# A change to a kernel

A Trainium2 kernel in raw Bass. Each change is traced through the code before it is run; then its result is given, and at the end why.

## The inputs

The reference program's inputs, by name, type and shape:

~~~text
x: float32 [2, 512, 128]
ctx_768: float32 [2, 154, 96]
L0_xattn_Wq: float32 [128, 128]
L0_xattn_bq: float32 [128]
L0_xattn_Wk: float32 [96, 128]
L0_xattn_bk: float32 [128]
L0_xattn_Wv: float32 [96, 128]
L0_xattn_bv: float32 [128]
L0_xattn_Wo: float32 [128, 128]
L0_xattn_bo: float32 [128]
L0_ffn_w_gate: int32 [384, 128]
L0_ffn_w_up: int32 [384, 128]
L0_ffn_w_down: int32 [128, 384]
L1_xattn_W_d2v: float32 [128, 96]
L1_xattn_b_d2v: float32 [128]
L1_xattn_W_img: float32 [128, 128]
L1_xattn_b_img: float32 [128]
L1_xattn_W_txt: float32 [128, 128]
L1_xattn_b_txt: float32 [128]
L1_xattn_W_att0: float32 [64, 128]
L1_xattn_b_att0: float32 [64]
L1_xattn_W_att1: float32 [64, 128]
L1_xattn_b_att1: float32 [64]
L1_xattn_W_f1: float32 [512, 256]
L1_xattn_b_f1: float32 [512]
L1_xattn_W_f2: float32 [128, 512]
L1_xattn_b_f2: float32 [128]
L1_ffn_sim_matrix: float32 [128, 16]
L1_ffn_gates: float32 [16]
L1_ffn_q_proj: float32 [16, 128, 128]
L1_ffn_k_proj: float32 [16, 128, 128]
L1_ffn_v_proj: float32 [16, 128, 128]
L1_ffn_o_proj: float32 [16, 128, 128]
~~~

## The kernel

This version passes the check below. Parts that the changes do not touch are left out, as marked.

~~~python
from contextlib import ExitStack
import concourse.bass as bass
from concourse import mybir
F32 = mybir.dt.float32
BF16 = mybir.dt.bfloat16
I32 = mybir.dt.int32
ALU = mybir.AluOpType
ACT = mybir.ActivationFunctionType
AX = mybir.AxisListType
EPS_LN = 1e-5
CLAMP = 10000.0
MAGIC = 12582912.0
NEG = -1.0e30
R = 128
def build(nc, x, ctx_kv, Wq, bq, Wk, bk, Wv, bv, Wo, bo, w_gate, w_up, w_down,
          W_d2v, b_d2v, W_img, b_img, W_txt, b_txt, W_att0, b_att0, W_att1, b_att1,
          W_f1, b_f1, W_f2, b_f2, sim_matrix, gates, q_proj, k_proj, v_proj, o_proj, out):
    B, T, C = x.shape
    NK, CK = ctx_kv.shape[1:]
    NT = B * T // R
    TB = T // R
    H = 16
    D = C // H
    HG = 4
    NG = H // HG
    NS = 4
    KM = R
    KT = NK - KM
    KP = 32
    KW = KM + KP
    HC = w_gate.shape[0] // R
    FC = W_f1.shape[0] // R
    E = sim_matrix.shape[1]
    HA = W_att0.shape[0]
    NC = B * NK
    SC0 = float(D) ** -0.5
    SC1 = float(C) ** -0.5
    with ExitStack() as stack:
        def sb(name, shape, dt=F32):
            return stack.enter_context(nc.sbuf_tensor(name, shape, dt))
        sems = {}
        def S(name):
            if name not in sems:
                sems[name] = stack.enter_context(nc.semaphore(name))
            return sems[name]
        PS = stack.enter_context(nc.psum_tensor("PS", [R, 8, 512], F32))
        def bank(k, n=512, off=0, rows=R):
            return PS[0:rows, k, off:off + n]
        ident = sb("ident", [R, R])
        identb = sb("identb", [R, R], BF16)
# ... lines 51 to 55 left out
        X = sb("X", [R, NT, C])
        XN = sb("XN", [R, NT, C])
        XNT = sb("XNT", [R, NT * R])
        XB = sb("XB", [R, NT, C])
# ... lines 60 to 63 left out
        CM = sb("CM", [R, B, CK])
        CT = sb("CT", [KT, B, CK])
        ctxT = sb("ctxT", [CK, B, NK])
        ctxTail = sb("ctxTail", [CK, B, HG, KP])
        Wq_s = sb("Wq_s", [R, C])
        Wk_s = sb("Wk_s", [CK, C])
        Wv_s = sb("Wv_s", [CK, C])
        Wo_s = sb("Wo_s", [R, C])
        cols = sb("cols", [R, 8])
        bfc = sb("bfc", [R, FC])
        rows_b = sb("rows_b", [R, 3, C])
        QT = sb("QT", [R, NT * R])
        KTs = sb("KTs", [R, B, NK])
        KBD = sb("KBD", [R, B, H, NK])
        VM = sb("VM", [R, B, H, D + 1])
        VT = sb("VT", [R, B, NG, HG, D + 1])
        SCL = sb("SCL", [R, NS, HG, NK])
        mx = sb("mx", [R, NS, HG])
        P0 = sb("P0", [R, 2, HG * KW])
        PT0 = sb("PT0", [R, 2, (HG + 1) * R])
        rec0 = sb("rec0", [R, H])
        ON = sb("ON", [R, H, D])
        OT = sb("OT", [R, R])
        WGi = sb("WGi", [R, 3, HC, C], I32)
        WGf = sb("WGf", [R, 3, HC, C])
        WGT = sb("WGT", [R, 3, HC, R])
        SG = sb("SG", [R, 2, T])
        HH = sb("HH", [R, HC, T])
        WL = [sb("WL0", [R, CK]), sb("WL1", [R, C]), sb("WL2", [R, C]), sb("WL3", [R, C]), sb("WL4", [R, C]),
              sb("WL5", [R, FC * 2 * C]), sb("WL6", [R, FC * R])]
        WQb = [sb(f"WQb{j}", list(WL[j].shape), BF16) for j in range(7)]
        WLt = sb("WLt", [R, FC * 2 * C], BF16)
        WQT = [sb("WQT0", [CK, R], BF16), sb("WQT1", [R, R], BF16), sb("WQT2", [R, R], BF16), sb("WQT3", [R, R], BF16),
               sb("WQT4", [R, R], BF16), sb("WQT5", [R, FC * 2, R], BF16), sb("WQT6", [R, FC, R], BF16)]
        wsum = sb("wsum", [R, 7])
        wsc = sb("wsc", [R, 7])
        wth = sb("wth", [R, 2, 7])
        amax = sb("amax", [R, 6])
        grow = sb("grow", [1, 6])
        isc = sb("isc", [R, 6])
        rinv = sb("rinv", [R, 6])
        osc = sb("osc", [R, 8])
        rounded = sb("rounded", [R, 2 * NC])
        QC = sb("QC", [CK, NC], BF16)
        VIS = sb("VIS", [R, NC])
        QV = sb("QV", [R, NC], BF16)
        IMG = sb("IMG", [R, NC])
        QI = sb("QI", [R, NC], BF16)
        KA = [sb(f"KA{l}", [R, B, NK]) for l in range(2)]
        KKm = [sb(f"KKm{l}", [R, B, R]) for l in range(2)]
        KKt = [sb(f"KKt{l}", [KT, B, R]) for l in range(2)]
        avg = sb("avg", [R, B])
        avga = sb("avga", [R, 2])
        avgr = sb("avgr", [R, B])
        QA = sb("QA", [R, B], BF16)
        f1b = sb("f1b", [R, FC, B])
        FT = sb("FT", [R, NT * R])
        RND = sb("RND", [R, NT * R])
        QX = sb("QX", [R, NT * R], BF16)
        QH = sb("QH", [R, FC, NT * R], BF16)
        HT = KBD[:, :, :, :].rearrange("p b h k -> p (b h k)")[:, 0:FC * NT * R].rearrange("p (k t) -> p k t", k=FC)
        mx1 = sb("mx1", [R, NT])
        nm1 = sb("nm1", [R, NT])
        den1 = sb("den1", [R, NT])
        rd1 = sb("rd1", [R, NT])
        P1 = SCL[:, 0:NT // HG, :, :].rearrange("p a h k -> p (a h) k")
        PM1 = QT
        PX1 = sb("PX1", [KT, NT * R])
        WE = sb("WE", [R, E, 3, C])
        OE = sb("OE", [R, E, C])
        SIM = sb("SIM", [R, E])
        SIM2 = sb("SIM2", [R, E])
        simr = sb("simr", [R, E])
        SIMN = sb("SIMN", [R, E])
# ... lines 138 to 141 left out
        LG = sb("LG", [R, NT, E])
        g1 = sb("g1", [R, NT, E])
# ... lines 144 to 149 left out
        RW = sb("RW", [R, NT, E])
        XE = sb("XE", [R, 2, T])
        free = KBD[:, :, :, :].rearrange("p b h k -> p (b h k)")
        qkT = free[:, 0:2 * NT * R].rearrange("p (m t) -> p m t", m=2)
        cmx = sb("cmx", [R, NT])
        cnm = sb("cnm", [R, NT])
        cden = sb("cden", [R, NT])
        crd = sb("crd", [R, NT])
        PC = P0[:, :, :].rearrange("p a k -> p (a k)")[:, 0:2 * T].rearrange("p (a t) -> p a t", a=2)
        PCT = PT0[:, :, :].rearrange("p a k -> p (a k)")[:, 0:2 * T].rearrange("p (a t) -> p a t", a=2)
        AOT = free[:, 2 * NT * R:3 * NT * R]
        VV = free[:, 3 * NT * R:4 * NT * R].rearrange("p (i c) -> p i c", i=NT)
        AO = XB
# ... lines 163 to 165 left out
        def _(sp):
            for b in range(B):
                sp.dma_start(X[:, b * TB:(b + 1) * TB, :], x[b].rearrange("(i p) c -> p i c", p=R)).then_inc(S("ld_x"), 16)
            sp.dma_start(CM[:, :, :], ctx_kv[:, 0:KM, :].rearrange("b p c -> p b c")).then_inc(S("ld_ctx"), 16)
            sp.dma_start(CT[:, :, :], ctx_kv[:, KM:NK, :].rearrange("b p c -> p b c")).then_inc(S("ld_ctx"), 16)
            sp.dma_start(Wq_s[:, :], Wq).then_inc(S("ld_attn"), 16)
            sp.dma_start(Wk_s[:, :], Wk).then_inc(S("ld_attn"), 16)
            sp.dma_start(Wv_s[:, :], Wv).then_inc(S("ld_attn"), 16)
            for k, v in enumerate((bq, bk)):
                sp.dma_start(cols[:, k:k + 1], v.rearrange("(p o) -> p o", o=1)).then_inc(S("ld_attn"), 16)
            sp.dma_start(rows_b[:, 0, :], bv.rearrange("(o c) -> o c", o=1).to_broadcast([R, C])).then_inc(S("ld_attn"), 16)
            sp.dma_start(Wo_s[:, :], Wo).then_inc(S("ld_wo"), 16)
            sp.dma_start(rows_b[:, 1, :], bo.rearrange("(o c) -> o c", o=1).to_broadcast([R, C])).then_inc(S("ld_wo"), 16)
            sp.dma_start(WGi[:, 0, :, :], w_gate.rearrange("(k p) c -> p k c", p=R)).then_inc(S("ld_ffn"), 16)
            sp.dma_start(WGi[:, 1, :, :], w_up.rearrange("(k p) c -> p k c", p=R)).then_inc(S("ld_ffn"), 16)
            sp.dma_start(WGi[:, 2, :, :], w_down.rearrange("p (k c) -> p k c", c=R)).then_inc(S("ld_ffn"), 16)
            for s in range(0, E, 4):
                for n in range(3):
                    sp.dma_start(WE[:, s:s + 4, n, :], we_src[n][s:s + 4].rearrange("e c h -> c e h")).then_inc(S("ld_we"), 16)
            for s in range(0, E, 4):
                sp.dma_start(OE[:, s:s + 4, :], o_proj[s:s + 4].rearrange("e c h -> c e h")).then_inc(S("ld_oe"), 16)
            for b in range(B):
                sp.wait_ge(S("out_ready"), b + 1)
                sp.dma_start(out[b].rearrange("(i p) c -> p i c", p=R), X[:, b * TB:(b + 1) * TB, :]).then_inc(S("st_out"), 16)
            sp.wait_ge(S("st_out"), 16 * B)
        @block.gpsimd
        def _(pool):
            pool.memset(ident[:, :], 0.0).then_inc(S("c0"), 1)
            pool.memset(ones[:, :], 1.0).then_inc(S("c0"), 1)
            pool.memset(headmask[:, :], 1.0).then_inc(S("c0"), 1)
            pool.memset(causal[:, :], 0.0).then_inc(S("c0"), 1)
            pool.memset(half[:, :], -0.5).then_inc(S("c0"), 1)
            pool.wait_ge(S("c0"), 5)
            pool.affine_select(out=ident[:, :], in_=ident[:, :], compare_op=ALU.not_equal, fill=1.0, base=0,
                               pattern=[[-1, R]], channel_multiplier=1).then_inc(S("c1"), 1)
            pool.affine_select(out=headmask[:, :], in_=headmask[:, :], compare_op=ALU.is_ge, fill=0.0, base=0,
                               pattern=[[-D, H]], channel_multiplier=1).then_inc(S("c1"), 1)
            pool.wait_ge(S("c1"), 2)
            pool.affine_select(out=headmask[:, :], in_=headmask[:, :], compare_op=ALU.is_ge, fill=0.0, base=D - 1,
                               pattern=[[D, H]], channel_multiplier=-1).then_inc(S("consts"), 1)
            pool.affine_select(out=causal[:, :], in_=causal[:, :], compare_op=ALU.is_ge, fill=NEG, base=0,
                               pattern=[[-1, R]], channel_multiplier=1).then_inc(S("consts"), 1)
            pool.tensor_copy(identb[:, :], ident[:, :]).then_inc(S("consts"), 1)
            pool.iota(down16[:, :], pattern=[[-1, E]], base=E, channel_multiplier=0,
                      allow_small_or_imprecise_dtypes=True).then_inc(S("consts"), 1)
            def rsqrt(dst, src, tmp, eps, ready, done, k, n):
                pool.wait_ge(ready, k)
                pool.tensor_scalar(tmp, src, 1.0, eps, ALU.mult, ALU.add).then_inc(S("p_eps"), 1)
                cnt[0] += 1
                pool.wait_ge(S("p_eps"), cnt[0])
                pool.tensor_tensor(dst, tmp, half[0:n, 0:1].to_broadcast(list(dst.shape)) if dst.shape[1] > NT else
                                   half[0:n, 0:dst.shape[1]], ALU.pow).then_inc(done, 1)
            cnt = [0]
            def ln_batch(stage, b):
                sl = slice(b * TB, (b + 1) * TB)
                rsqrt(rstd[:, sl], mv[:, sl, 1], vare[:, sl], EPS_LN, S(f"ln{stage}_var"), S(f"ln{stage}_rstd"), b + 1, R)
            def ln_rstd(stage):
                for b in range(B):
                    ln_batch(stage, b)
            pool.wait_ge(S("consts"), 4)
            ln_rstd(1)
            for n in range(NT * NG):
                pool.wait_ge(S("rowmax"), n + 1)
                pool.tensor_tensor(SCL[:, n % NS, :, :], SCL[:, n % NS, :, :], mx[:, n % NS, :].unsqueeze(2).to_broadcast([R, HG, NK]),
                                   ALU.subtract).then_inc(S("shifted"), 1)
                if n == NG * TB + 8:
                    ln_batch(2, 0)
            pool.wait_ge(S("sim_sum"), 1)
            pool.tensor_scalar(SIM2[:, :], SIM2[:, :], 1.0, 1e-12, ALU.mult, ALU.add).then_inc(S("p_sim"), 1)
            pool.wait_ge(S("p_sim"), 1)
            for k in range(0, E, NT):
                pool.tensor_tensor(simr[:, k:k + NT], SIM2[:, k:k + NT], half[:, :], ALU.pow).then_inc(S("p_sim"), 1)
            pool.wait_ge(S("p_sim"), 1 + E // NT)
            pool.tensor_tensor(SIMN[:, :], SIM[:, :], simr[:, :], ALU.mult).then_inc(S("simn"), 1)
            ln_batch(2, 1)
            ln_rstd(3)
            ln_rstd(4)
            for b in range(B):
                sl = slice(b * TB, (b + 1) * TB)
                rsqrt(rn[:, sl], ssq[:, sl], vare[:, sl], 1e-12, S("ssq"), S("rn"), TB * (b + 1), R)
        @block.scalar
        def _(act):
            for j, w in enumerate((W_d2v, W_img, W_txt, W_att0, W_att1)):
                act.dma_start(WL[j][0:w.shape[0], :], w).then_inc(S("ld_wl"), 16)
            act.dma_start(WL[5][:, :].rearrange("p (k c) -> p k c", k=FC), W_f1.rearrange("(k p) c -> p k c", p=R)).then_inc(S("ld_wl"), 16)
            act.dma_start(WL[6][:, :], W_f2).then_inc(S("ld_wl"), 16)
            for k, v in enumerate((b_d2v, b_img, b_txt)):
                act.dma_start(cols[:, 2 + k:3 + k], v.rearrange("(p o) -> p o", o=1)).then_inc(S("ld_bl"), 16)
            for k, v in enumerate((b_att0, b_att1)):
                for d in range(2):
                    act.dma_start(cols[d * HA:(d + 1) * HA, 5 + k:6 + k], v.rearrange("(p o) -> p o", o=1)).then_inc(S("ld_bl"), 16)
            with nc.allow_non_contiguous_dma(reason="a bias of 512 values, one per partition and chunk"):
                act.dma_start(bfc[:, :], b_f1.rearrange("(k p) -> p k", p=R)).then_inc(S("ld_bl"), 16)
# ... lines 259 to 300 left out
            for k in range(FC):
                act.activation(HT[:, k, :], HT[:, k, :], ACT.Copy, scale=rinv[:, 5:6], bias=MAGIC).then_inc(S("h_rnd"), 1)
            for i in range(NT):
                act.wait_ge(S("ln4_xn"), i + 1)
# ... lines 305 to 307 left out
            act.wait_ge(S("gshift"), 1)
            act.activation(g3[:, :, :], g2[:, :, :], ACT.Exp).then_inc(S("gexp"), 1)
            for b in range(B):
                act.wait_ge(S("expert"), (b + 1) * E)
                act.activation(qkT[:, 0, b * T:(b + 1) * T], bank(3 * b), ACT.Copy).then_inc(S("qkv_out"), 1)
                act.activation(VV[:, b * TB:(b + 1) * TB, :].rearrange("p i c -> p (i c)"), bank(3 * b + 2), ACT.Copy).then_inc(S("qkv_out"), 1)
                for q in range(TB):
                    n = b * TB + q
                    act.wait_ge(S("cnm"), n + 1)
                    if n >= 2:
                        act.wait_ge(S("pc_turned"), n - 1)
                    act.activation(PC[:, n % 2, 0:(q + 1) * R], bank(3 * b, (q + 1) * R), ACT.Exp, bias=cnm[:, n:n + 1],
                                   scale=SC1, accum_out=cden[:, n:n + 1]).then_inc(S("pc"), 1)
                    act.wait_ge(S("pc_turned"), n + 1)
                    if n >= 2:
                        act.wait_ge(S("cpv"), n - 1)
                    act.activation(PCT[:, n % 2, 0:(q + 1) * R], bank(3 * b + 1, (q + 1) * R), ACT.Copy).then_inc(S("pcT"), 1)
        @block.tensor
        def _(pe):
            def turn(dst, src, n=R, idn=ident):
                return pe.transpose(dst, src, idn[0:n, 0:n])
            def ln_turn(stage, banks):
                for b in range(B):
                    for i in range(TB):
                        t = b * TB + i
                        pe.wait_ge(S(f"ln{stage}_xn"), t + 1)
                        last = turn(bank(banks[b], R, i * R), XN[:, t, :])
                    last.then_inc(S(f"ln{stage}_T"), 1)
# ... lines 336 to 369 left out
            def turn_probs(n):
                pe.wait_ge(S("probs"), n + 1)
                if n >= 1:
                    pe.wait_ge(S("probsT"), n)
                for j in range(HG):
                    turn(bank(4, R, j * R), P0[:, n % 2, j * KM:(j + 1) * KM])
                turn(bank(5, R), P0[:, n % 2, HG * KM:]).then_inc(S("probs_turned"), 1)
# ... lines 377 to 389 left out
            def turn_heads(i):
                pe.wait_ge(S("on"), i + 1)
                if i >= 1:
                    pe.wait_ge(S("x1"), i)
                turn(bank(7, R), ON[:, :, :].rearrange("p h d -> p (h d)")).then_inc(S("oT_ps"), 1)
            def project(i):
                pe.wait_ge(S("oT"), i + 1)
                pe.matmul(bank(7, C, R), OT[:, :], Wo_s[:, :], start=True, stop=True).then_inc(S("attn"), 1)
# ... lines 398 to 414 left out
            def bview(k, n, off, rows=R):
                return bank(k).bitcast(BF16)[0:rows, off:off + n]
# ... lines 417 to 424 left out
            def column_turn(k):
                pe.wait_ge(S("amax"), k + 1)
                pe.transpose(bank(6, R, 0, 1), amax[:, k:k + 1], ident[:, :]).then_inc(S("mxT"), 1)
            def spread(k):
                pe.wait_ge(S("mxr"), k + 1)
                pe.matmul(bank(6, 1), ones[0:1, :], grow[0:1, k:k + 1], start=True, stop=True).then_inc(S("mxb"), 1)
            def spread_max(k):
                column_turn(k)
                spread(k)
# ... lines 434 to 534 left out
            def weights_row(m):
                b, e = m // E % 2, m % E
                if m >= 2:
                    pe.wait_ge(S("xe"), m - 1)
                for i in range(TB):
                    last = pe.transpose(bank(6 + m % 2, R, i * R), RW[:, b * TB + i, e:e + 1].to_broadcast([R, R]), ident[:, :])
                last.then_inc(S("wrow"), 1)
            def expert(m):
                ph, e = divmod(m, E)
                pe.wait_ge(S("xe"), m + 1)
                first, end = e == 0, e == E - 1
                xe = XE[:, m % 2, :]
                if ph < 2:
                    k0 = 3 * ph
                    for q in range(2):
                        pe.matmul(bank(k0 + q), WE[:, e, q, :], xe, start=first, stop=end)
                    for i in range(TB):
                        last = pe.matmul(bank(k0 + 2, C, i * R), xe[:, i * R:(i + 1) * R], WE[:, e, 2, :],
                                         start=first and i == 0, stop=end, skip_group_check=True)
                else:
                    for i in range(TB):
                        last = pe.matmul(bank(ph - 2, C, i * R), xe[:, i * R:(i + 1) * R], OE[:, e, :],
                                         start=first and i == 0, stop=end, skip_group_check=True)
                last.then_inc(S("expert"), 1)
            def causal_step(b, t):
                k0 = 3 * b
                if 2 <= t < TB + 2:
                    q = t - 2
                    n = b * TB + q
                    pe.wait_ge(S("pcT"), n + 1)
                    if q:
                        pe.wait_ge(S("ao"), n)
                    for k in range(q + 1):
                        last = pe.matmul(bank(k0 + 2, C), PCT[:, n % 2, k * R:(k + 1) * R], VV[:, b * TB + k, :], start=k == 0, stop=k == q)
                    last.then_inc(S("cpv"), 1)
                if 1 <= t < TB + 1:
                    q = t - 1
                    n = b * TB + q
                    pe.wait_ge(S("pc"), n + 1)
                    if q:
                        pe.wait_ge(S("pcT"), n)
                    for k in range(q + 1):
                        last = turn(bank(k0 + 1, R, k * R), PC[:, n % 2, k * R:(k + 1) * R])
                    last.then_inc(S("pc_turned"), 1)
                if t < TB:
                    n = b * TB + t
                    if t == 0:
                        pe.wait_ge(S("qkv_out"), 3 * (b + 1))
                    pe.matmul(bank(k0, (t + 1) * R), qkT[:, 0, n * R:(n + 1) * R], qkT[:, 1, b * T:b * T + (t + 1) * R],
                              start=True, stop=True).then_inc(S("cscore"), 1)
                if t == TB + 3:
                    pe.wait_ge(S("ao"), (b + 1) * TB)
                    for i in range(TB):
                        last = turn(bank(k0 + 1, R, i * R), AO[:, b * TB + i, :])
                    last.then_inc(S("aoT_ps"), 1)
            pe.wait_ge(S("rw"), 1)
            pe.wait_ge(S("ld_we"), 16 * 12)
            weights_row(0)
            for m in range(4 * E):
                ph, e = divmod(m, E)
                if m + 1 < 4 * E:
                    weights_row(m + 1)
                if m == 2 * E:
                    pe.wait_ge(S("ld_oe"), 16 * 4)
# ... lines 599 to 601 left out
        @block.vector
        def _(v):
            chain = [0]
            def link(ins):
                chain[0] += 1
                ins.then_inc(S("v_chain"), 1)
                v.wait_ge(S("v_chain"), chain[0])
            def ln_stats(stage, i):
                link(v.bn_stats(stats[:, i, :], X[:, i, :]))
                a = v.bn_aggr(mv[:, i, :], stats[:, i, :])
                if i % TB == TB - 1:
                    a.then_inc(S(f"ln{stage}_var"), 1)
                else:
                    link(a)
            def ln_norm(stage, i):
                v.wait_ge(S(f"ln{stage}_rstd"), i // TB + 1)
                v.tensor_scalar(XN[:, i, :], X[:, i, :], mv[:, i, 0:1], rstd[:, i:i + 1], ALU.subtract, ALU.mult)\
                    .then_inc(S(f"ln{stage}_xn"), 1)
            def ln_out(stage, b, k):
                v.wait_ge(S(f"ln{stage}_T"), b + 1)
                v.tensor_copy(XNT[:, b * T:(b + 1) * T], bank(k)).then_inc(S(f"ln{stage}_XT"), 1)
# ... lines 623 to 637 left out
            v.tensor_copy(ctxT[:, :, :], cps).then_inc(S("ctxT"), 1)
            for b in range(B):
                v.tensor_copy(ctxTail[:, b, :, 0:KT], cps[:, b, KM:NK].unsqueeze(1).to_broadcast([CK, HG, KT])).then_inc(S("ctxT"), 1)
# ... lines 641 to 666 left out
            v.tensor_tensor(XB[:, :, :], X[:, :, :], rows_b[:, 1, :].unsqueeze(1).to_broadcast([R, NT, C]), ALU.add).then_inc(S("xb"), 1)
# ... lines 668 to 682 left out
            v.tensor_scalar(wth[:, 1, :], wsc[:, :], -0.5, None, ALU.mult).then_inc(S("wth"), 1)
            v.wait_ge(S("simsum_ps"), 1)
            v.tensor_copy(SIM2[:, :], bank(4, E)).then_inc(S("sim_sum"), 1)
            def clip(n):
                v.wait_ge(S("scores"), n + 1)
                if n >= NS:
                    v.wait_ge(S("probs"), n - NS + 1)
                src = PS[:, 2 * (n % 2):2 * (n % 2) + 2, 0:2 * NK]
                v.tensor_scalar(SCL[:, n % NS, :, :].rearrange("p (a h) k -> p a (h k)", a=2), src, CLAMP, -CLAMP, ALU.min, ALU.max)\
                    .then_inc(S("clipped"), 1)
            def row_max(n):
                v.wait_ge(S("clipped"), n + 1)
                v.tensor_reduce(mx[:, n % NS, :], SCL[:, n % NS, :, :], AX.X, ALU.max).then_inc(S("rowmax"), 1)
            def normalise(i):
                v.wait_ge(S("pv"), NG * (i + 1))
                if i:
                    v.wait_ge(S("oT_ps"), i)
                o = bank(6, H * (D + 1)).rearrange("p (h d) -> p h d", h=H)
                link(v.reciprocal(rec0[:, :].unsqueeze(2), o[:, :, D:D + 1]))
                v.tensor_tensor(ON[:, :, :], o[:, :, 0:D], rec0[:, :].unsqueeze(2).to_broadcast([R, H, D]), ALU.mult).then_inc(S("on"), 1)
            def take_heads(i):
                v.wait_ge(S("oT_ps"), i + 1)
                v.tensor_copy(OT[:, :], bank(7, R)).then_inc(S("oT"), 1)
            def add_residual(i):
                v.wait_ge(S("attn"), i + 1)
                v.tensor_tensor(X[:, i, :], bank(7, C, R), XB[:, i, :], ALU.add).then_inc(S("x1"), 1)
                v.wait_ge(S("x1"), i + 1)
                ln_stats(2, i)
# ... lines 711 to 741 left out
            def bview(k, n, off, rows=R):
                return bank(k).bitcast(BF16)[0:rows, off:off + n]
# ... lines 744 to 756 left out
            def largest(k):
                v.wait_ge(S("mxT"), k + 1)
                v.tensor_reduce(grow[0:1, k:k + 1], bank(6, R, 0, 1), AX.X, ALU.max).then_inc(S("mxr"), 1)
            def step_size(k):
                v.wait_ge(S("mxb"), k + 1)
                link(v.tensor_scalar(isc[:, k:k + 1], bank(6, 1), 1e-8, 1.0 / 127.0, ALU.max, ALU.mult))
                v.reciprocal(rinv[:, k:k + 1], isc[:, k:k + 1]).then_inc(S("sc"), 1)
                v.wait_ge(S("sc"), k + 1)
            def quantise(dst, src, tmp, k, done):
                link(v.tensor_scalar(tmp, src, rinv[0:src.shape[0], k:k + 1], MAGIC, ALU.mult, ALU.add))
                v.tensor_scalar(dst, tmp, MAGIC, 127.0, ALU.subtract, ALU.min).then_inc(done, 1)
# ... lines 768 to 770 left out
            v.tensor_reduce(amax[0:CK, 0:1], cT, AX.X, ALU.max, apply_absolute_value=True).then_inc(S("amax"), 1)
# ... lines 772 to 781 left out
                    v.tensor_reduce(amax[:, 1:2], VIS[:, :], AX.X, ALU.max, apply_absolute_value=True).then_inc(S("amax"), 1)
# ... lines 783 to 789 left out
                    v.tensor_reduce(amax[:, 2:3], IMG[:, :], AX.X, ALU.max, apply_absolute_value=True).then_inc(S("amax"), 1)
# ... lines 791 to 830 left out
            v.tensor_reduce(amax[:, 3:4], XN[:, :, :].rearrange("p i c -> p (i c)"), AX.X, ALU.max, apply_absolute_value=True).then_inc(S("amax"), 1)
            for b in range(B):
                ln_out(3, b, b)
            v.tensor_tensor(XB[:, :, :], X[:, :, :], rows_b[:, 2, :].unsqueeze(1).to_broadcast([R, NT, C]), ALU.add).then_inc(S("xb"), 1)
# ... lines 835 to 847 left out
                v.tensor_scalar(nm1[:, :], mx1[:, :], -SC1, None, ALU.mult).then_inc(S("nm1"), 1)
# ... lines 849 to 862 left out
            v.tensor_reduce(amax[:, 4:5], avga[:, :], AX.X, ALU.max).then_inc(S("amax"), 1)
# ... lines 864 to 875 left out
            v.tensor_reduce(amax[:, 5:6], HT[:, :, :].rearrange("p k t -> p (k t)"), AX.X, ALU.max).then_inc(S("amax"), 1)
# ... lines 877 to 896 left out
            def wide(col):
                return col.unsqueeze(2).to_broadcast([R, NT, E])
# ... lines 899 to 919 left out
            link(v.tensor_scalar(g2[:, :, :], LG[:, :, :], 0.0, None, ALU.max))
            v.tensor_tensor(g2[:, :, :], g2[:, :, :], wide(r1[:, :]), ALU.subtract).then_inc(S("gshift"), 1)
            v.wait_ge(S("gexp"), 1)
            link(v.tensor_tensor(g3[:, :, :], g3[:, :, :], msk[:, :, :], ALU.mult))
            link(v.tensor_reduce(r2[:, :], g3[:, :, :], AX.X, ALU.add))
            link(v.reciprocal(r1[:, :], r2[:, :]))
            v.tensor_tensor(RW[:, :, :], g3[:, :, :], wide(r1[:, :]), ALU.mult).then_inc(S("rw"), 1)
            def weigh(m):
                ph = m // E
                b = ph % 2
                src = XNT if ph < 2 else AOT
                v.wait_ge(S("wrow"), m + 1)
                if ph >= 2 and m % E == 0:
                    v.wait_ge(S("aoT"), b + 1)
                if m >= 2:
                    v.wait_ge(S("expert"), m - 1)
                v.tensor_tensor(XE[:, m % 2, :], src[:, b * T:(b + 1) * T], bank(6 + m % 2), ALU.mult).then_inc(S("xe"), 1)
            def causal_vector(b, t):
                k0 = 3 * b
                if 3 <= t < TB + 3:
                    n = b * TB + t - 3
                    v.wait_ge(S("cpv"), n + 1)
                    link(v.reciprocal(crd[:, n:n + 1], cden[:, n:n + 1]))
                    v.tensor_scalar(AO[:, n, :], bank(k0 + 2, C), crd[:, n:n + 1], None, ALU.mult).then_inc(S("ao"), 1)
                if t < TB:
                    n = b * TB + t
                    v.wait_ge(S("cscore"), n + 1)
                    dg = bank(k0, R, t * R)
                    link(v.tensor_tensor(dg, dg, causal[:, :], ALU.add))
                    link(v.tensor_reduce(cmx[:, n:n + 1], bank(k0, (t + 1) * R), AX.X, ALU.max))
                    v.tensor_scalar(cnm[:, n:n + 1], cmx[:, n:n + 1], -SC1, None, ALU.mult).then_inc(S("cnm"), 1)
                if t == TB + 3:
                    v.wait_ge(S("aoT_ps"), b + 1)
                    v.tensor_copy(AOT[:, b * T:(b + 1) * T], bank(k0 + 1)).then_inc(S("aoT"), 1)
            weigh(0)
            for m in range(4 * E):
                ph, e = divmod(m, E)
                if m + 1 < 4 * E:
                    weigh(m + 1)
                if ph in (1, 2) and e == 0:
                    v.wait_ge(S("expert"), m)
                    v.tensor_copy(qkT[:, 1, (ph - 1) * T:ph * T], bank(3 * (ph - 1) + 1)).then_inc(S("qkv_out"), 1)
                if ph in (1, 2) and 1 <= e <= TB + 4:
                    causal_vector(ph - 1, e - 1)
                if ph >= 2 and e == E - 1:
                    b = ph - 2
                    v.wait_ge(S("expert"), m + 1)
                    xb = X[:, b * TB:(b + 1) * TB, :].rearrange("p i c -> p (i c)")
                    v.tensor_tensor(xb, xb, bank(b), ALU.add).then_inc(S("out_ready"), 1)
_INS = ['x', 'ctx_768', 'L0_xattn_Wq', 'L0_xattn_bq', 'L0_xattn_Wk', 'L0_xattn_bk', 'L0_xattn_Wv', 'L0_xattn_bv',
# ... lines 970 to 974 left out
def kernel(**inputs):
# ... lines 976 to 981 left out
    for name in _INS:
        a = _np.ascontiguousarray(inputs[name])
        arrays[f"in_{name}"] = a
        args.append(nc.dram_tensor(f"in_{name}", a.shape, _mybir.dt.from_np(a.dtype), kind="ExternalInput").ap())
    shape = tuple(inputs['x'].shape)
    args.append(nc.dram_tensor("out_0", shape, _mybir.dt.float32, kind="ExternalOutput").ap())
# ... lines 988 to 991 left out
~~~

## The check

Each version is built for the chip and then run in the instruction-level simulator with its race detector on. The run must end, and the outputs must be finite and agree with the reference within bounds. A version can fail by a data race, a semaphore race, a deadlock, NaN or inf, wrong values, a read of memory that it has not written, or a refusal by the build. The simulator fills memory that was never written with NaN and refuses most reads of bytes that still belong to an earlier tile.

## Change 1, to the kernel above

~~~diff
--- before.py
+++ after.py
@@ -3,6 +3,7 @@
 from concourse import mybir
 F32 = mybir.dt.float32
 BF16 = mybir.dt.bfloat16
+F32R = mybir.dt.float32r
 I32 = mybir.dt.int32
 ALU = mybir.AluOpType
 ACT = mybir.ActivationFunctionType
@@ -23,6 +24,7 @@
     D = C // H
     HG = 4
     NG = H // HG
+    NX = 3
     NS = 4
     KM = R
     KT = NK - KM
@@ -38,11 +40,20 @@
     with ExitStack() as stack:
         def sb(name, shape, dt=F32):
             return stack.enter_context(nc.sbuf_tensor(name, shape, dt))
+        early = ExitStack()
+        def eb(name, shape, dt=F32):
+            return early.enter_context(nc.sbuf_tensor(name, shape, dt))
         sems = {}
         def S(name):
             if name not in sems:
                 sems[name] = stack.enter_context(nc.semaphore(name))
             return sems[name]
+        def low_ready(m):
+            if m < 2 * E:
+                return S("xlo"), m + 1
+            if m % 2:
+                return S("xlo_gpsimd"), (m - 2 * E + 1) // 2
+            return S("xlo"), 2 * E + (m - 2 * E) // 2 + 1
         PS = stack.enter_context(nc.psum_tensor("PS", [R, 8, 512], F32))
         def bank(k, n=512, off=0, rows=R):
             return PS[0:rows, k, off:off + n]
@@ -61,74 +72,7 @@
         mv = sb("mv", [R, NT, 2])
         vare = sb("vare", [R, NT])
         rstd = sb("rstd", [R, NT])
-        CM = sb("CM", [R, B, CK])
-        CT = sb("CT", [KT, B, CK])
-        ctxT = sb("ctxT", [CK, B, NK])
-        ctxTail = sb("ctxTail", [CK, B, HG, KP])
-        Wq_s = sb("Wq_s", [R, C])
-        Wk_s = sb("Wk_s", [CK, C])
-        Wv_s = sb("Wv_s", [CK, C])
-        Wo_s = sb("Wo_s", [R, C])
-        cols = sb("cols", [R, 8])
-        bfc = sb("bfc", [R, FC])
-        rows_b = sb("rows_b", [R, 3, C])
-        QT = sb("QT", [R, NT * R])
-        KTs = sb("KTs", [R, B, NK])
-        KBD = sb("KBD", [R, B, H, NK])
-        VM = sb("VM", [R, B, H, D + 1])
-        VT = sb("VT", [R, B, NG, HG, D + 1])
-        SCL = sb("SCL", [R, NS, HG, NK])
-        mx = sb("mx", [R, NS, HG])
-        P0 = sb("P0", [R, 2, HG * KW])
-        PT0 = sb("PT0", [R, 2, (HG + 1) * R])
-        rec0 = sb("rec0", [R, H])
-        ON = sb("ON", [R, H, D])
-        OT = sb("OT", [R, R])
-        WGi = sb("WGi", [R, 3, HC, C], I32)
-        WGf = sb("WGf", [R, 3, HC, C])
-        WGT = sb("WGT", [R, 3, HC, R])
-        SG = sb("SG", [R, 2, T])
-        HH = sb("HH", [R, HC, T])
-        WL = [sb("WL0", [R, CK]), sb("WL1", [R, C]), sb("WL2", [R, C]), sb("WL3", [R, C]), sb("WL4", [R, C]),
-              sb("WL5", [R, FC * 2 * C]), sb("WL6", [R, FC * R])]
-        WQb = [sb(f"WQb{j}", list(WL[j].shape), BF16) for j in range(7)]
-        WLt = sb("WLt", [R, FC * 2 * C], BF16)
-        WQT = [sb("WQT0", [CK, R], BF16), sb("WQT1", [R, R], BF16), sb("WQT2", [R, R], BF16), sb("WQT3", [R, R], BF16),
-               sb("WQT4", [R, R], BF16), sb("WQT5", [R, FC * 2, R], BF16), sb("WQT6", [R, FC, R], BF16)]
-        wsum = sb("wsum", [R, 7])
-        wsc = sb("wsc", [R, 7])
-        wth = sb("wth", [R, 2, 7])
-        amax = sb("amax", [R, 6])
-        grow = sb("grow", [1, 6])
-        isc = sb("isc", [R, 6])
-        rinv = sb("rinv", [R, 6])
-        osc = sb("osc", [R, 8])
-        rounded = sb("rounded", [R, 2 * NC])
-        QC = sb("QC", [CK, NC], BF16)
-        VIS = sb("VIS", [R, NC])
-        QV = sb("QV", [R, NC], BF16)
-        IMG = sb("IMG", [R, NC])
-        QI = sb("QI", [R, NC], BF16)
-        KA = [sb(f"KA{l}", [R, B, NK]) for l in range(2)]
-        KKm = [sb(f"KKm{l}", [R, B, R]) for l in range(2)]
-        KKt = [sb(f"KKt{l}", [KT, B, R]) for l in range(2)]
-        avg = sb("avg", [R, B])
-        avga = sb("avga", [R, 2])
-        avgr = sb("avgr", [R, B])
-        QA = sb("QA", [R, B], BF16)
-        f1b = sb("f1b", [R, FC, B])
-        FT = sb("FT", [R, NT * R])
-        RND = sb("RND", [R, NT * R])
-        QX = sb("QX", [R, NT * R], BF16)
-        QH = sb("QH", [R, FC, NT * R], BF16)
-        HT = KBD[:, :, :, :].rearrange("p b h k -> p (b h k)")[:, 0:FC * NT * R].rearrange("p (k t) -> p k t", k=FC)
-        mx1 = sb("mx1", [R, NT])
-        nm1 = sb("nm1", [R, NT])
-        den1 = sb("den1", [R, NT])
-        rd1 = sb("rd1", [R, NT])
-        P1 = SCL[:, 0:NT // HG, :, :].rearrange("p a h k -> p (a h) k")
-        PM1 = QT
-        PX1 = sb("PX1", [KT, NT * R])
+        SEL = sb("SEL", [96, E, R], BF16)
         WE = sb("WE", [R, E, 3, C])
         OE = sb("OE", [R, E, C])
         SIM = sb("SIM", [R, E])
@@ -148,17 +92,95 @@
         r1 = sb("r1", [R, NT])
         r2 = sb("r2", [R, NT])
         RW = sb("RW", [R, NT, E])
-        XE = sb("XE", [R, 2, T])
-        free = KBD[:, :, :, :].rearrange("p b h k -> p (b h k)")
-        qkT = free[:, 0:2 * NT * R].rearrange("p (m t) -> p m t", m=2)
+        CM = eb("CM", [R, B, CK])
+        CT = eb("CT", [KT, B, CK])
+        ctxT = eb("ctxT", [CK, B, NK])
+        ctxTail = eb("ctxTail", [CK, B, HG, KP])
+        Wq_s = eb("Wq_s", [R, C])
+        Wk_s = eb("Wk_s", [CK, C])
+        Wv_s = eb("Wv_s", [CK, C])
+        Wo_s = eb("Wo_s", [R, C])
+        cols = eb("cols", [R, 8])
+        bfc = eb("bfc", [R, FC])
+        rows_b = eb("rows_b", [R, 3, C])
+        QT = eb("QT", [R, NT * R])
+        KTs = eb("KTs", [R, B, NK])
+        KBD = eb("KBD", [R, B, H, NK])
+        VM = eb("VM", [R, B, H, D + 1])
+        VT = eb("VT", [R, B, NG, HG, D + 1])
+        SCL = eb("SCL", [R, NS, HG, NK])
+        mx = eb("mx", [R, NS, HG])
+        P0 = eb("P0", [R, 2, HG * KW])
+        PT0 = eb("PT0", [R, 2, (HG + 1) * R])
+        rec0 = eb("rec0", [R, H])
+        ON = eb("ON", [R, H, D])
+        OT = eb("OT", [R, R])
+        WGi = eb("WGi", [R, 3, HC, C], I32)
+        WGf = eb("WGf", [R, 3, HC, C])
+        WGT = eb("WGT", [R, 3, HC, R])
+        SG = eb("SG", [R, 2, T])
+        HH = eb("HH", [R, HC, T])
+        WL = [eb("WL0", [R, CK]), eb("WL1", [R, C]), eb("WL2", [R, C]), eb("WL3", [R, C]), eb("WL4", [R, C]),
+              eb("WL5", [R, FC * 2 * C]), eb("WL6", [R, FC * R])]
+        WQb = [eb(f"WQb{j}", list(WL[j].shape), BF16) for j in range(7)]
+        WLt = eb("WLt", [R, FC * 2 * C], BF16)
+        WQT = [eb("WQT0", [CK, R], BF16), eb("WQT1", [R, R], BF16), eb("WQT2", [R, R], BF16), eb("WQT3", [R, R], BF16),
+               eb("WQT4", [R, R], BF16), eb("WQT5", [R, FC * 2, R], BF16), eb("WQT6", [R, FC, R], BF16)]
+        wsum = eb("wsum", [R, 7])
+        wsc = eb("wsc", [R, 7])
+        wth = eb("wth", [R, 2, 7])
+        amax = eb("amax", [R, 6])
+        grow = eb("grow", [1, 6])
+        isc = eb("isc", [R, 6])
+        rinv = eb("rinv", [R, 6])
+        osc = eb("osc", [R, 8])
+        rounded = eb("rounded", [R, 2 * NC])
+        QC = eb("QC", [CK, NC], BF16)
+        VIS = eb("VIS", [R, NC])
+        QV = eb("QV", [R, NC], BF16)
+        IMG = eb("IMG", [R, NC])
+        QI = eb("QI", [R, NC], BF16)
+        KA = [eb(f"KA{l}", [R, B, NK]) for l in range(2)]
+        KKm = [eb(f"KKm{l}", [R, B, R]) for l in range(2)]
+        KKt = [eb(f"KKt{l}", [KT, B, R]) for l in range(2)]
+        avg = eb("avg", [R, B])
+        avga = eb("avga", [R, 2])
+        avgr = eb("avgr", [R, B])
+        QA = eb("QA", [R, B], BF16)
+        f1b = eb("f1b", [R, FC, B])
+        FT = eb("FT", [R, NT * R])
+        RND = eb("RND", [R, NT * R])
+        QX = eb("QX", [R, NT * R], BF16)
+        QH = eb("QH", [R, FC, NT * R], BF16)
+        HT = KBD[:, :, :, :].rearrange("p b h k -> p (b h k)")[:, 0:FC * NT * R].rearrange("p (k t) -> p k t", k=FC)
+        mx1 = eb("mx1", [R, NT])
+        nm1 = eb("nm1", [R, NT])
+        den1 = eb("den1", [R, NT])
+        rd1 = eb("rd1", [R, NT])
+        P1 = SCL[:, 0:NT // HG, :, :].rearrange("p a h k -> p (a h) k")
+        PM1 = QT
+        PX1 = eb("PX1", [KT, NT * R])
+        early.close()
+        WEh = sb("WEh", [R, E, 3, C], F32R)
+        WEl = sb("WEl", [R, E, 3, C], F32R)
+        OEh = sb("OEh", [R, E, C], F32R)
+        OEl = sb("OEl", [R, E, C], F32R)
+        XE = sb("XE", [R, NX, T])
+        XEh = sb("XEh", [R, NX, T], F32R)
+        XEl = sb("XEl", [R, NX, T], F32R)
+        RWS = sb("RWS", [R, NT, 96], BF16)
+        RWT = sb("RWT", [96, NT * R], BF16)
+        qkT = sb("qkT", [R, 2, NT * R])
+        VC = sb("VC", [R, T])
+        VV = sb("VV", [R, NT, C])
+        AOT = sb("AOT", [R, NT * R])
+        OC = sb("OC", [R, T])
         cmx = sb("cmx", [R, NT])
         cnm = sb("cnm", [R, NT])
         cden = sb("cden", [R, NT])
         crd = sb("crd", [R, NT])
-        PC = P0[:, :, :].rearrange("p a k -> p (a k)")[:, 0:2 * T].rearrange("p (a t) -> p a t", a=2)
-        PCT = PT0[:, :, :].rearrange("p a k -> p (a k)")[:, 0:2 * T].rearrange("p (a t) -> p a t", a=2)
-        AOT = free[:, 2 * NT * R:3 * NT * R]
-        VV = free[:, 3 * NT * R:4 * NT * R].rearrange("p (i c) -> p i c", i=NT)
+        PC = sb("PC", [R, 2, T])
+        PCT = sb("PCT", [R, 2, T])
         AO = XB
         block = stack.enter_context(nc.Block())
         we_src = [q_proj, k_proj, v_proj]
@@ -208,6 +230,13 @@
             pool.tensor_copy(identb[:, :], ident[:, :]).then_inc(S("consts"), 1)
             pool.iota(down16[:, :], pattern=[[-1, E]], base=E, channel_multiplier=0,
                       allow_small_or_imprecise_dtypes=True).then_inc(S("consts"), 1)
+            pool.memset(SEL[:, :, :], 0.0).then_inc(S("sel0"), 1)
+            pool.wait_ge(S("sel0"), 1)
+            for k in range(3):
+                part = SEL[32 * k:32 * k + 32, :, :]
+                pool.affine_select(out=part, in_=part, compare_op=ALU.not_equal, fill=1.0, base=0,
+                                   pattern=[[-1, E], [0, R]], channel_multiplier=1).then_inc(S("sel"), 1)
+                pool.wait_ge(S("sel"), k + 1)
             def rsqrt(dst, src, tmp, eps, ready, done, k, n):
                 pool.wait_ge(ready, k)
                 pool.tensor_scalar(tmp, src, 1.0, eps, ALU.mult, ALU.add).then_inc(S("p_eps"), 1)
@@ -243,6 +272,19 @@
             for b in range(B):
                 sl = slice(b * TB, (b + 1) * TB)
                 rsqrt(rn[:, sl], ssq[:, sl], vare[:, sl], 1e-12, S("ssq"), S("rn"), TB * (b + 1), R)
+            def low_part(m):
+                pool.wait_ge(S("xhi"), m + 1)
+                if m >= NX:
+                    pool.wait_ge(S("expert"), m - NX + 1)
+                pool.tensor_tensor(XEl[:, m % NX, :], XE[:, m % NX, :], XEh[:, m % NX, :].bitcast(F32), ALU.subtract).then_inc(S("xlo_gpsimd"), 1)
+            for e in range(E):
+                pool.wait_ge(S("w_hi"), e + 1)
+                pool.tensor_tensor(WEl[:, e, :, :], WE[:, e, :, :], WEh[:, e, :, :].bitcast(F32), ALU.subtract).then_inc(S("w_lo"), 1)
+            for e in range(0, E, 4):
+                pool.wait_ge(S("o_hi"), e // 4 + 1)
+                pool.tensor_tensor(OEl[:, e:e + 4, :], OE[:, e:e + 4, :], OEh[:, e:e + 4, :].bitcast(F32), ALU.subtract).then_inc(S("o_lo"), 1)
+            for m in range(2 * E + 1, 4 * E, 2):
+                low_part(m)
         @block.scalar
         def _(act):
             for j, w in enumerate((W_d2v, W_img, W_txt, W_att0, W_att1)):
@@ -307,21 +349,61 @@
                 act.activation(sq[:, :], XN[:, i, :], ACT.Square, accum_out=ssq[:, i:i + 1]).then_inc(S("ssq"), 1)
             act.wait_ge(S("gshift"), 1)
             act.activation(g3[:, :, :], g2[:, :, :], ACT.Exp).then_inc(S("gexp"), 1)
-            for b in range(B):
-                act.wait_ge(S("expert"), (b + 1) * E)
-                act.activation(qkT[:, 0, b * T:(b + 1) * T], bank(3 * b), ACT.Copy).then_inc(S("qkv_out"), 1)
-                act.activation(VV[:, b * TB:(b + 1) * TB, :].rearrange("p i c -> p (i c)"), bank(3 * b + 2), ACT.Copy).then_inc(S("qkv_out"), 1)
-                for q in range(TB):
+            def high_part(m):
+                act.wait_ge(S("xe"), m + 1)
+                if m >= NX:
+                    act.wait_ge(S("expert"), m - NX + 1)
+                act.activation(XEh[:, m % NX, :], XE[:, m % NX, :], ACT.Copy).then_inc(S("xhi"), 1)
+            def weight_high(e):
+                act.activation(WEh[:, e, :, :], WE[:, e, :, :], ACT.Copy).then_inc(S("w_hi"), 1)
+            def causal_scalar(b, t):
+                k0 = 3 * b
+                if 1 <= t < TB + 1:
+                    q = t - 1
                     n = b * TB + q
+                    act.wait_ge(S("pc_turned"), n + 1)
+                    if n >= 2:
+                        act.wait_ge(S("cpv"), n - 1)
+                    act.activation(PCT[:, n % 2, 0:(q + 1) * R], bank(k0 + 1, (q + 1) * R), ACT.Copy).then_inc(S("pcT"), 1)
+                if t < TB:
+                    n = b * TB + t
                     act.wait_ge(S("cnm"), n + 1)
                     if n >= 2:
                         act.wait_ge(S("pc_turned"), n - 1)
-                    act.activation(PC[:, n % 2, 0:(q + 1) * R], bank(3 * b, (q + 1) * R), ACT.Exp, bias=cnm[:, n:n + 1],
+                    act.activation(PC[:, n % 2, 0:(t + 1) * R], bank(k0, (t + 1) * R), ACT.Exp, bias=cnm[:, n:n + 1],
                                    scale=SC1, accum_out=cden[:, n:n + 1]).then_inc(S("pc"), 1)
-                    act.wait_ge(S("pc_turned"), n + 1)
-                    if n >= 2:
-                        act.wait_ge(S("cpv"), n - 1)
-                    act.activation(PCT[:, n % 2, 0:(q + 1) * R], bank(3 * b + 1, (q + 1) * R), ACT.Copy).then_inc(S("pcT"), 1)
+                if t == 0:
+                    act.wait_ge(S("v_turned"), b + 1)
+                    act.activation(VV[:, b * TB:(b + 1) * TB, :].rearrange("p i c -> p (i c)"), bank(k0 + 2), ACT.Copy).then_inc(S("vv"), 1)
+            act.wait_ge(S("ld_we"), 16 * 12)
+            act.wait_ge(S("ld_oe"), 16 * 4)
+            act.wait_ge(S("bn_f2"), 2)
+            for e in range(2):
+                weight_high(e)
+            high_part(0)
+            for m in range(4 * E):
+                ph, e = divmod(m, E)
+                if m + 1 < 4 * E:
+                    high_part(m + 1)
+                if ph == 0 and e + 2 < E:
+                    weight_high(e + 2)
+                if ph == 1 and e % 4 == 0:
+                    act.activation(OEh[:, e:e + 4, :], OE[:, e:e + 4, :], ACT.Copy).then_inc(S("o_hi"), 1)
+                if ph in (1, 2) and e == 0:
+                    b = ph - 1
+                    act.wait_ge(S("expert"), m)
+                    act.activation(qkT[:, 0, b * T:(b + 1) * T], bank(3 * b), ACT.Copy).then_inc(S("qkv_out"), 1)
+                    if b:
+                        act.wait_ge(S("v_turned"), b)
+                    act.activation(VC[:, :], bank(3 * b + 2), ACT.Copy).then_inc(S("qkv_out"), 1)
+                if ph in (1, 2) and 1 <= e <= TB + 4:
+                    causal_scalar(ph - 1, e - 1)
+                if ph == 3 and e == 0:
+                    act.wait_ge(S("expert"), m)
+                    act.activation(OC[:, :], bank(0), ACT.Copy).then_inc(S("oc"), 1)
+            act.wait_ge(S("expert"), 4 * E)
+            act.wait_ge(S("oc_turned"), 1)
+            act.activation(OC[:, :], bank(1), ACT.Copy).then_inc(S("oc"), 1)
         @block.tensor
         def _(pe):
             def turn(dst, src, n=R, idn=ident):
@@ -536,32 +618,38 @@
                 b, e = m // E % 2, m % E
                 if m >= 2:
                     pe.wait_ge(S("xe"), m - 1)
-                for i in range(TB):
-                    last = pe.transpose(bank(6 + m % 2, R, i * R), RW[:, b * TB + i, e:e + 1].to_broadcast([R, R]), ident[:, :])
-                last.then_inc(S("wrow"), 1)
+                pe.matmul(bank(6 + m % 2), SEL[:, e, :], RWT[:, b * T:(b + 1) * T], start=True, stop=True).then_inc(S("wrow"), 1)
+            def product(k, hi, lo, m, first, end):
+                xh, xl = XEh[:, m % NX, :], XEl[:, m % NX, :]
+                pe.matmul(bank(k), hi, xh, start=first, stop=False)
+                pe.matmul(bank(k), lo, xh, start=False, stop=False)
+                return pe.matmul(bank(k), hi, xl, start=False, stop=end)
             def expert(m):
                 ph, e = divmod(m, E)
-                pe.wait_ge(S("xe"), m + 1)
+                if ph == 0:
+                    pe.wait_ge(S("w_lo"), e + 1)
+                if ph == 2 and e % 4 == 0:
+                    pe.wait_ge(S("o_lo"), e // 4 + 1)
+                pe.wait_ge(*low_ready(m))
                 first, end = e == 0, e == E - 1
-                xe = XE[:, m % 2, :]
                 if ph < 2:
-                    k0 = 3 * ph
-                    for q in range(2):
-                        pe.matmul(bank(k0 + q), WE[:, e, q, :], xe, start=first, stop=end)
-                    for i in range(TB):
-                        last = pe.matmul(bank(k0 + 2, C, i * R), xe[:, i * R:(i + 1) * R], WE[:, e, 2, :],
-                                         start=first and i == 0, stop=end, skip_group_check=True)
+                    for q in range(3):
+                        last = product(3 * ph + q, WEh[:, e, q, :], WEl[:, e, q, :], m, first, end)
                 else:
-                    for i in range(TB):
-                        last = pe.matmul(bank(ph - 2, C, i * R), xe[:, i * R:(i + 1) * R], OE[:, e, :],
-                                         start=first and i == 0, stop=end, skip_group_check=True)
+                    last = product(ph - 2, OEh[:, e, :], OEl[:, e, :], m, first, end)
                 last.then_inc(S("expert"), 1)
+            def turn_out(b):
+                pe.wait_ge(S("oc"), b + 1)
+                for i in range(TB):
+                    last = turn(bank(2 - 2 * b, R, i * R), OC[:, i * R:(i + 1) * R])
+                last.then_inc(S("oc_turned"), 1)
             def causal_step(b, t):
                 k0 = 3 * b
                 if 2 <= t < TB + 2:
                     q = t - 2
                     n = b * TB + q
                     pe.wait_ge(S("pcT"), n + 1)
+                    pe.wait_ge(S("vv"), b + 1)
                     if q:
                         pe.wait_ge(S("ao"), n)
                     for k in range(q + 1):
@@ -582,23 +670,33 @@
                         pe.wait_ge(S("qkv_out"), 3 * (b + 1))
                     pe.matmul(bank(k0, (t + 1) * R), qkT[:, 0, n * R:(n + 1) * R], qkT[:, 1, b * T:b * T + (t + 1) * R],
                               start=True, stop=True).then_inc(S("cscore"), 1)
+                if t == 0:
+                    for i in range(TB):
+                        last = turn(bank(k0 + 2, R, i * R), VC[:, i * R:(i + 1) * R])
+                    last.then_inc(S("v_turned"), 1)
                 if t == TB + 3:
                     pe.wait_ge(S("ao"), (b + 1) * TB)
                     for i in range(TB):
                         last = turn(bank(k0 + 1, R, i * R), AO[:, b * TB + i, :])
                     last.then_inc(S("aoT_ps"), 1)
-            pe.wait_ge(S("rw"), 1)
-            pe.wait_ge(S("ld_we"), 16 * 12)
-            weights_row(0)
+            pe.wait_ge(S("rw_parts"), 1)
+            for i in range(NT):
+                last = turn(bank(6).bitcast(BF16)[0:96, i * R:(i + 1) * R], RWS[:, i, :], R, identb)
+            last.then_inc(S("rwT_ps"), 1)
+            pe.wait_ge(S("rwT"), 1)
+            pe.wait_ge(S("sel"), 3)
+            for m in range(3):
+                weights_row(m)
             for m in range(4 * E):
                 ph, e = divmod(m, E)
-                if m + 1 < 4 * E:
-                    weights_row(m + 1)
-                if m == 2 * E:
-                    pe.wait_ge(S("ld_oe"), 16 * 4)
+                if m + 3 < 4 * E:
+                    weights_row(m + 3)
                 expert(m)
                 if ph in (1, 2) and 1 <= e <= TB + 4:
                     causal_step(ph - 1, e - 1)
+                if ph == 3 and e == 1:
+                    turn_out(0)
+            turn_out(1)
         @block.vector
         def _(v):
             chain = [0]
@@ -924,6 +1022,15 @@
             link(v.tensor_reduce(r2[:, :], g3[:, :, :], AX.X, ALU.add))
             link(v.reciprocal(r1[:, :], r2[:, :]))
             v.tensor_tensor(RW[:, :, :], g3[:, :, :], wide(r1[:, :]), ALU.mult).then_inc(S("rw"), 1)
+            v.wait_ge(S("rw"), 1)
+            rws = [RWS[:, :, 32 * k:32 * k + E] for k in range(3)]
+            link(v.memset(RWS[:, :, :], 0.0))
+            link(v.tensor_copy(rws[0], RW[:, :, :]))
+            link(v.tensor_tensor(g1[:, :, :], RW[:, :, :], rws[0], ALU.subtract))
+            link(v.tensor_copy(rws[1], g1[:, :, :]))
+            v.tensor_tensor(rws[2], g1[:, :, :], rws[1], ALU.subtract).then_inc(S("rw_parts"), 1)
+            v.wait_ge(S("rwT_ps"), 1)
+            v.tensor_copy(RWT[:, :], bank(6).bitcast(BF16)[0:96, :]).then_inc(S("rwT"), 1)
             def weigh(m):
                 ph = m // E
                 b = ph % 2
@@ -931,9 +1038,16 @@
                 v.wait_ge(S("wrow"), m + 1)
                 if ph >= 2 and m % E == 0:
                     v.wait_ge(S("aoT"), b + 1)
-                if m >= 2:
-                    v.wait_ge(S("expert"), m - 1)
-                v.tensor_tensor(XE[:, m % 2, :], src[:, b * T:(b + 1) * T], bank(6 + m % 2), ALU.mult).then_inc(S("xe"), 1)
+                if m >= NX:
+                    v.wait_ge(*low_ready(m - NX))
+                v.tensor_tensor(XE[:, m % NX, :], src[:, b * T:(b + 1) * T], bank(6 + m % 2), ALU.mult).then_inc(S("xe"), 1)
+            def low_part(m):
+                if m >= 2 * E and m % 2:
+                    return
+                v.wait_ge(S("xhi"), m + 1)
+                if m >= NX:
+                    v.wait_ge(S("expert"), m - NX + 1)
+                v.tensor_tensor(XEl[:, m % NX, :], XE[:, m % NX, :], XEh[:, m % NX, :].bitcast(F32), ALU.subtract).then_inc(S("xlo"), 1)
             def causal_vector(b, t):
                 k0 = 3 * b
                 if 3 <= t < TB + 3:
@@ -951,21 +1065,27 @@
                 if t == TB + 3:
                     v.wait_ge(S("aoT_ps"), b + 1)
                     v.tensor_copy(AOT[:, b * T:(b + 1) * T], bank(k0 + 1)).then_inc(S("aoT"), 1)
+            def add_out(b):
+                v.wait_ge(S("oc_turned"), b + 1)
+                xb = X[:, b * TB:(b + 1) * TB, :].rearrange("p i c -> p (i c)")
+                v.tensor_tensor(xb, xb, bank(2 - 2 * b), ALU.add).then_inc(S("out_ready"), 1)
             weigh(0)
+            weigh(1)
+            low_part(0)
             for m in range(4 * E):
                 ph, e = divmod(m, E)
+                if m + 2 < 4 * E:
+                    weigh(m + 2)
                 if m + 1 < 4 * E:
-                    weigh(m + 1)
+                    low_part(m + 1)
                 if ph in (1, 2) and e == 0:
                     v.wait_ge(S("expert"), m)
                     v.tensor_copy(qkT[:, 1, (ph - 1) * T:ph * T], bank(3 * (ph - 1) + 1)).then_inc(S("qkv_out"), 1)
                 if ph in (1, 2) and 1 <= e <= TB + 4:
                     causal_vector(ph - 1, e - 1)
-                if ph >= 2 and e == E - 1:
-                    b = ph - 2
-                    v.wait_ge(S("expert"), m + 1)
-                    xb = X[:, b * TB:(b + 1) * TB, :].rearrange("p i c -> p (i c)")
-                    v.tensor_tensor(xb, xb, bank(b), ALU.add).then_inc(S("out_ready"), 1)
+                if ph == 3 and e == 2:
+                    add_out(0)
+            add_out(1)
 _INS = ['x', 'ctx_768', 'L0_xattn_Wq', 'L0_xattn_bq', 'L0_xattn_Wk', 'L0_xattn_bk', 'L0_xattn_Wv', 'L0_xattn_bv',
         'L0_xattn_Wo', 'L0_xattn_bo', 'L0_ffn_w_gate', 'L0_ffn_w_up', 'L0_ffn_w_down', 'L1_xattn_W_d2v',
         'L1_xattn_b_d2v', 'L1_xattn_W_img', 'L1_xattn_b_img', 'L1_xattn_W_txt', 'L1_xattn_b_txt', 'L1_xattn_W_att0',
~~~

### Trace

**Step 1. Inventory.**
- Header: `F32R`, `NX = 3`, the `early` stack with `eb`, and `low_ready(m)` choosing `xlo` or `xlo_gpsimd`.
- Buffers: front-stage tensors move to `eb`. `SEL` is new before them. After `early.close()` come `WEh/WEl/OEh/OEl`, `XE/XEh/XEl`, `RWS/RWT`, `qkT/VC/VV/AOT/OC`, and `PC/PCT`.
- Pool: builds `SEL` (`sel0`, `sel`), then `WEl`, `OEl` and the odd `low_part` for m > 2E.
- Scalar: `high_part`, `weight_high`, `OEh`, `causal_scalar`, and copies to `VC` and `OC`.
- Tensor: row weights by `SEL`/`RWT` matmul, three-product experts, transposes of `VC` and `OC`, lookahead 3.
- Vector: `RWS` split, `RWT` copy, lookahead-2 `weigh`, `low_part`, `add_out`.

**Step 2. Sizes.** `ld_we` 16*12 gives E = 16. NT = 8, TB = 4, T = 512, C = 128 and B = 2 fit the banks and views. Late bytes per partition: weights 24576*2 + 8192*2 = 65536; `XE*` 3*6144 = 18432; `RWS` 1536 and `RWT` 2048; `qkT` 8192; `VC`, `OC` 2048 each; `VV`, `AOT` 4096 each; `PC`, `PCT` 4096 each. The sum is about 116 KB, plus a printed permanent part near 55 KB, under the roughly 208 KiB usable. In the early layout `SEL` adds 4096 and the old `XE` (2*512*4 = 4096) leaves, so that peak does not grow. Some sizes are in omitted lines, but growth there is nil.

**Step 3. Do late buffers trample early ones still in use?** No `sb` tensor is allocated between the `eb` calls, so `early.close()` frees one contiguous top. The names remain Python handles, and instructions still address them. The first late write is `link(v.memset(RWS...))`, after `gexp` and `rw`. `WEh` is written by scalar after `act.wait_ge(S("gshift"), 1)`, which vector raises after the routing logits. Those logits depend on LN4 and hence on layer 1's results, so printed consumers of `HT` lie upstream. `XNT`, `XB`, `X`, `RW`, `g1` and `WE` are all permanent. Some last early readers are unprinted; nothing printed shows one outside the chain. Scalar also waits for `bn_f2` to reach 2; its increments are in omitted lines.

**Step 4. `SEL` and `RWT`.** `affine_select` on partitions 32k..32k+31 evaluates p - e; equality is filled with 1, leaving rows 16..31 zero. `sel` reaches 1, 2, 3, and tensor waits for 3. `RWS` is zeroed before its parts are written, so no column is unwritten. Each dependent vector write is linked. Eight bf16 transposes of [128,96] give 96 rows by 1024 half-words, exactly bank 6. Does a non-accumulating transpose hurt? Nothing there accumulates, runs are even and aligned, and the copy is gated by `rwT_ps`. `weights_row(0)` overwrites bank 6 only after `rwT`. The matmul has K = 96, N = 512, both operands bf16, and sums the three bf16 parts of each weight.

**Step 5. Slot reuse.** For m = 3, `weigh(3)` overwrites `XE` slot 0 after `low_ready(0)` = (`xlo`, 1). That low part itself waited on `xhi` 1, covering both readers. `XEh` and `XEl` slot 0 wait for `expert` 1, so expert 0 has finished. A middle trip is m = 35: it waits `low_ready(32)` = (`xlo`, 33), and vector has made 32 low parts plus m = 32. For m = 36, `low_ready(33)` = (`xlo_gpsimd`, 1), the first Pool part. The last, m = 63, is (63-32+1)//2 = 16, the last Pool increment. Each semaphore has one incrementing engine, so the split does not mix counts.

**Step 6. Does the lookahead deadlock?** Tensor trip m issues `weights_row(m+3)`, waiting `xe` >= m+2, which `weigh(m+1)` raises in vector trip m-1. Vector trip m needs `wrow` m+3 from tensor trip m-1. `low_part(m+1)` needs `xhi` m+2 from scalar trip m, whose gates are `xe` m+2 and `expert` m-1. Start: `weights_row(2)` needs only `xe` 1. End: `m + 3 < 4 * E` stops rows at 63. Banks 6 and 7 are rewritten only after `xe` m-1, so the reader two rows back is done.

**Step 7. Weights.** At trip 0 `w_hi` reaches 2, then scalar makes e+2 each trip. Pool follows one by one, and `expert(e)` waits `w_lo` e+1. `OEh` is made at trips 16, 20, 24, 28; `expert(32)` needs `o_lo` 1. Pool starts `low_part(33)` after four `o_hi`, all raised by trip 28. No cycle. Removed tensor waits on `ld_we`, `ld_oe` now sit on scalar and reach Pool and tensor through `w_hi`, `o_hi`.

**Step 8. Causal stage.** For b = 0, `VC` is filled at scalar trip 16; tensor trip 17 waits `qkv_out` 3, then scores and turns `VC` into bank 2. Scalar copies bank 2 to `VV` after `v_turned` 1, and the first PV matmul waits `vv` 1. Is scalar's new order safe? At t it copies turn t-1 before exponentiating t. Tensor t first needs `pcT` of t-2 (scalar t-1), then `pc` of t-1 (scalar t-1), and `ao` of t-3, which vector does before waiting for score t. At t = 3 that is `pcT` 2, `vv` 1, `ao` 1: all available. Score t overwrites bank 0 only after `pc` t. For b = 1, `VC` reuse waits `v_turned` 1. `aoT` 1 comes at trip 24 before `weigh(32)` in trip 30; `aoT` 2 at trip 40 before `weigh(48)` in trip 46.

**Step 9. Outputs and layout.** `hi` as stationary gives [h, T], so V and the output need transposing, and both get it. `OC` is read from bank 0 after `expert` 48; phase 3 writes bank 1. `turn_out(0)` uses bank 2, whose last readers are covered by `ao`. `OC` is rewritten after `oc_turned` 1, and `turn_out(1)` uses bank 0 after `oc` 2, past scalar's read. `add_out` uses matching banks 2 and 0.

**Step 10. Operands and accuracy.** Pool touches SBUF only. Both f32r operands are written under that dtype, and residuals use a F32 view. Only lo*lo is dropped. Each product opens its bank with `start` once and owns the whole bank. The Trainium skill does not say how f32r rounds, but the residual absorbs a rounding of the high part.

**Step 11. Weighing.** No fault follows from the printed lines. The riskiest access is the overlay of freed front-stage bytes, closed by `act.wait_ge(S("gshift"), 1)` for scalar and by the `gexp`/`rw` order for vector. What remains open is an unseen early reader, the count of `bn_f2`, and acceptance of closed tensors. The forecast is a pass.

Verdict before the run: it passes the check (chance of passing: 80 in 100).

### Result

The version passed the check.

## Why change 1 passed

A near version failed with a data race:

~~~text
RaceCondition: Serialization hazard (Pool instruction with Q7 core 0 reading SBUF partitions 32-47 then Pool instruction with Q7 core 2 reading SBUF partitions 32-47): the earlier instruction is Pool instruction #19 and engine Pool is only synchronized with Pool instructions through #17 when the current instruction issues; two Q7 cores both reading, or both writing, the same 16 SBUF partitions at the same time can corrupt data and hang the Pool engine (seen on trn2 hardware). Make the Pool engine wait for the earlier instruction's completion before it issues the current one.
Earlier instruction:
[cut]
~~~

From that version to this one (the hunks that bear on the fault; 5 others are left out):

~~~diff
--- before.py
+++ after.py
@@ -231,4 +237,5 @@
                 pool.affine_select(out=part, in_=part, compare_op=ALU.not_equal, fill=1.0, base=0,
                                    pattern=[[-1, E], [0, R]], channel_multiplier=1).then_inc(S("sel"), 1)
+                pool.wait_ge(S("sel"), k + 1)
             def rsqrt(dst, src, tmp, eps, ready, done, k, n):
                 pool.wait_ge(ready, k)
~~~

The easiest break is the new `SEL` build on Pool. Each `affine_select` on `SEL[32 * k:32 * k + 32, :, :]` starts at partition 32k, so for k = 1 core 0 handles partitions 32-47. A full-height Pool instruction from partition 0 gives those partitions to core 2. The rule comes from the message: two Q7 cores must not both read, or both write, the same 16 partitions at once. The Trainium skill adds that consecutive Pool instructions are no barrier between cores.

The near version lacked `pool.wait_ge(S("sel"), k + 1)`. Its message has core 0 reading 32-47 in instruction #19, with Pool synchronized only through #17. That fits the k = 1 select. The message does not name the later one; likely it is the `tensor_scalar` in `rsqrt`, the next full-height Pool instruction. The three selects cover disjoint partitions, so they do not collide with each other. Waits on `ready` and on `consts` 4 cover none of them.

With the added line Pool waits for `sel` 1, 2 and 3 before going on. The wait for 2 closes the reported pair; the wait for 3 closes the same hazard for k = 2. Before k = 1, the `sel0` and `sel` 1 waits put the 96-partition memset and the first select behind. The simulator pass is the only run of this version; a chip run is not run.

The trace in hindsight. The forecast was right, but the deciding place was never tested. Step 4 counts `sel` to 3 for tensor and does not look at the Pool waits or at which core serves which partitions. Step 10 only says "Pool touches SBUF only".

Step 3 is false in "The first late write is `link(v.memset(RWS...))`". Scalar's `weight_high(0)` is not ordered behind `rw` or that memset, so the `WEh` write can come first. The step does give scalar's own `gshift` wait.

The slot, bank and semaphore counts in steps 5 to 9 recount correctly. Step 3's early readers and `bn_f2` rest on left-out lines. The pass settles, for the checker, the space, the use of closed tensors and the f32r accuracy.

To carry over. When raw Pool code adds instructions whose operands start at a partition other than 0, work out which core serves each 16 partitions there and in the neighbouring Pool instructions, and find a Pool wait on completion wherever the same partitions change core.
